# A change to a kernel

A Trainium2 kernel in Tile. Each change is traced through the code before it is run; then its result is given, and at the end why.

## The inputs

The reference program's inputs, by name, type and shape:

~~~text
x: float32 [4, 256, 256]
fside_BxSxS_0: float32 [4, 256, 256]
cond_512: float32 [4, 64]
L0_cond_w: float32 [256]
L0_cond_u: float32 [256]
L0_attn_w_qkv: float32 [256, 8192]
L0_attn_w_z: float32 [256, 4096]
L0_attn_w_b: float32 [256, 32]
L0_attn_w_a: float32 [256, 32]
L0_attn_conv_w: float32 [8192, 4]
L0_attn_dt_bias: float32 [32]
L0_attn_a_log: float32 [32]
L0_attn_norm_w: float32 [128]
L0_attn_w_out: float32 [4096, 256]
L0_cond2_w: float32 [256]
L0_cond2_u: float32 [256]
L0_ffn_gate_w: float32 [64, 256]
L0_ffn_gate_bias: float32 [64]
L0_ffn_w1: float32 [64, 64, 256]
L0_ffn_w2: float32 [64, 256, 64]
L0_ffn_shared_up: float32 [256, 256]
L0_ffn_shared_down: float32 [256, 256]
L1_cond_w: float32 [256]
L1_cond_u: float32 [256]
L1_attn_W_in: float32 [1024, 256]
L1_attn_conv_w: float32 [512, 512]
L1_attn_W_x: float32 [160, 512]
L1_attn_W_dt: float32 [512, 128]
L1_attn_b_dt: float32 [512]
L1_attn_D: float32 [512]
L1_attn_W_out: float32 [256, 512]
L1_cond2_w: float32 [256]
L1_cond2_u: float32 [256]
L1_ffn_w_router: float32 [256, 8]
L1_ffn_w_fc: float32 [8, 256, 256]
L1_ffn_w_proj: float32 [8, 256, 256]
~~~

## The kernel

This version passes the check below. Parts that the changes do not touch are left out, as marked.

~~~python
from contextlib import ExitStack
import numpy as np
import concourse.bass as bass
import concourse.tile as tile
from concourse import mybir
from concourse._compat import with_exitstack
F32 = mybir.dt.float32
AF = mybir.ActivationFunctionType
ALU = mybir.AluOpType
AX = mybir.AxisListType
PSUM = bass.MemoryType.PSUM
P = 128
B, T, C = 4, 256, 256
NTOK = B * T
NH = 16
BIG = 3.0e38
KM, LT, IDENT, SL = range(4)
def _constants():
# ... lines 19 to 22 left out
    m[:, LT] = r <= c
# ... lines 24 to 32 stand in the diff
    return np.ascontiguousarray(np.broadcast_to(m[None], (P, 8, 8)))
# ... lines 34 to 38 left out
def _all(a):
    return np.ascontiguousarray(np.broadcast_to(a[None], (P, *a.shape)))
def _lay_out(i):
# ... lines 42 to 48 stand in the diff
    wu = [i[f"{n}_{v}"] for n in ("L0_cond", "L0_cond2", "L1_cond", "L1_cond2") for v in "wu"]
    d["wu"] = np.ascontiguousarray(np.stack(wu).reshape(4, 2, 2, P).transpose(3, 0, 1, 2))
# ... lines 51 to 58 left out
    wz = _rows(i["L0_attn_w_z"]).reshape(P, 2, NH, 256)
    d["wz"] = np.ascontiguousarray(wz.transpose(2, 0, 1, 3))
    wo = i["L0_attn_w_out"].reshape(NH, 2, P, C)
# ... lines 62 to 84 left out
def _over(ap, axis, n):
    ap = ap.unsqueeze(axis)
    shape = list(ap.shape)
    shape[axis] = n
    return ap.to_broadcast(shape)
# ... lines 90 to 100 left out
            setattr(self, name, Ordered(tc, getattr(tc.nc, name)))
# ... lines 102 to 108 stand in the diff
            self.slots.made += 1
    def __call__(self):
        if self.tile is None:
            self.tile = self.pool.tile(
                self.shape, F32, name=self.name, tag=self.tag, bufs=self.bufs
            )
# ... lines 115 to 131 stand in the diff
        o.before, o.after, o.bufs = set(), [], []
        o.order = n = len(self.ops)
        for accesses, write in ((r, False), (w, True)):
            for at in accesses:
                buf, parts = at if isinstance(at, tuple) else (at, None)
                for other, its, wrote in buf.history:
                    if (write or wrote) and (parts is None or its is None or parts & its):
                        o.before.add(other)
                if write and parts is None:
                    buf.history.clear()
# ... lines 142 to 152 stand in the diff
    def urgency(self):
        latest = [0.0] * len(self.ops)
        for o in reversed(self.ops):
            ends = [latest[i] - self.hop(o, self.ops[i]) for i in o.after]
            if o.due is not None:
                ends.append(o.due)
            latest[o.order] = min(ends) - o.cost
        return latest
    def place(self, o):
        t = 0.0
        for buf in o.bufs:
            if buf.placed:
                continue
            slots, spare = buf.slots, 0
# ... lines 167 to 169 left out
            else:
# ... lines 171 to 188 stand in the diff
                rest.pop()
            self.base = latest[rest[-1]]
            for e, ops in waiting.items():
                starts = []
                for o in ops:
                    place = self.place(o)
# ... lines 195 to 210 left out
                    if at <= first
# ... lines 212 to 254 stand in the diff
    return 0.16 + 0.00104 * n
def _pool(n):
    return 0.1 + 0.0023 * n
# ... lines 258 to 283 stand in the diff
        R = self.buf([P, 32, 32], "Rt", 1)
# ... lines 285 to 358 stand in the diff
                            u.wo()[:, v, cc * P : cc * P + P],
                            u.oT()[:, v, :],
# ... lines 361 to 378 stand in the diff
            "SP",
            0.1,
            lambda: p.e.sync.dma_start(out=to(), in_=p.t[name][self.h]),
            [],
            [to],
            late=3.0,
        )
        return to
    def four(self, x, n):
        return x[self.s][:, n, 2 * self.h : 2 * self.h + 2, :].rearrange("p v b -> p (v b)")
    def problems(self, ps, lhsT, rhs, transpose=False):
        e = self.p.e
        for q in range(4):
            o = ps()[:, q * P : q * P + P]
            if transpose:
                e.tensor.transpose(o, lhsT(q), rhs(q))
            else:
                e.tensor.matmul(o, lhsT(q), rhs(q), start=True, stop=True)
    def convolved(self, w, at, ci, name):
# ... lines 398 to 404 stand in the diff
                    ps(),
                    w()[:, k, at * P : at * P + P],
                    p.act[s][:, k, :],
                    start=k == 0,
                    stop=k == 1,
# ... lines 410 to 416 stand in the diff
            lambda: e.scalar.activation(acc(), psv(), AF.Copy, scale=p.convw[:, ci, 3:4]),
# ... lines 418 to 420 left out
        for d in (1, 2, 3):
            def tap(d=d):
                to = acc()[:, :, d:]
# ... lines 424 to 433 left out
    def products(self):
        p, s, h = self.p, self.s, self.h
        e, op = p.e, p.tape.op
# ... lines 437 to 443 stand in the diff
                def emit(n=n, j=j, acc=acc):
                    e.scalar.activation(
                        kq[n]()[:, :, j, :], acc()[:, :, n * P : n * P + P], AF.Silu
                    )
                op("ACT", _act(256), emit, [acc], [(kq[n], {j})], table="silu")
# ... lines 449 to 455 stand in the diff
                    e.tensor.matmul(
                        ps()[:, b * 256 : b * 256 + 256],
                        kq[n]()[:, b, 0, :],
                        kq[n]()[:, b].rearrange("p j d -> p (j d)"),
# ... lines 460 to 466 stand in the diff
                    ps().rearrange("p (b j d) -> p b j d", b=2, j=2),
                    _over(p.consts[:, KM : LT + 1, :], 1, 2),
                    ALU.mult,
                )
# ... lines 471 to 477 stand in the diff
                for n in range(2):
# ... lines 479 to 485 stand in the diff
                        self.k_tok(), ps()[:, :256].rearrange("p (b d) -> p b d", b=2)
                    )
                op("ACT", _act(256), keep, [ps], [self.k_tok])
            def squares(j=j, ps=ps):
                for q in range(4):
                    e.scalar.activation(
# ... lines 492 to 494 left out
                        accum_out=sums()[:, j, q : q + 1],
# ... lines 496 to 507 stand in the diff
        )
# ... lines 509 to 515 left out
        def weights():
            tt(c(), p.beta[s][:, :, 2 * h : 2 * h + 2, :], _over(ki(), 2, 2), ALU.mult)
# ... lines 518 to 524 stand in the diff
                self.four(p.decE, 0),
                ALU.mult,
# ... lines 527 to 530 left out
        op(
# ... lines 532 to 535 left out
            [self.kn],
        )
# ... lines 538 to 548 stand in the diff
            op("POOL", 1.05, steps, [gate], [slg])
            op(
                "PE",
                _mm(128, 4),
                lambda ps=ps, slg=slg: self.problems(
                    ps, lambda q: slg()[:, q, :], lambda q: p.const(LT)
# ... lines 555 to 560 stand in the diff
                _act(512),
                lambda ps=ps, dec=dec: e.scalar.activation(
# ... lines 563 to 566 left out
                table="exp",
# ... lines 568 to 572 left out
            for j in range(2):
                def masked(n=n, j=j, dec=dec, at=at):
                    to = self.rows(n) if j == 0 else at()
                    tt(
                        to.rearrange("p (v b) d -> p v b d", v=2),
                        dec().rearrange("p (v b) d -> p v b d", v=2),
                        _over(kqm[n]()[:, j], 1, 2),
# ... lines 580 to 586 stand in the diff
    def rows(self, n):
        at = 8 * self.place + 4 * n
        return self.group.X()[:, at : at + 4, :]
    def values(self):
        p, h = self.p, self.h
        e, op = p.e, p.tape.op
        w = self.load("wv")
        self.vo = self.buf([P, 2, 2, 2, P], "vo", 2)
        for v in range(2):
            acc = self.convolved(w, v, 2 * NH + 2 * h + v, f"v{v}")
            op(
                "ACT",
                _act(512),
                lambda acc=acc: e.scalar.activation(acc(), acc(), AF.Silu),
                [],
                [acc],
                table="silu",
            )
            ps = p.ps(f"vt{v}_{self.tag}")
            def turn(acc=acc, ps=ps):
                for n in range(2):
                    for b in range(2):
                        at = (2 * n + b) * P
# ... lines 610 to 616 stand in the diff
                    self.vo()[:, :, v],
                    ps().rearrange("p (n b d) -> p n b d", n=2, b=2),
                    norms.to_broadcast([P, 2, 2, P]),
                    ALU.mult,
                )
            op("DVE", _dve(512), scaled, [ps, self.kn], [(self.vo, {(0, v), (1, v)})])
    def inverse(self):
# ... lines 624 to 630 stand in the diff
            for q in range(8):
                e.tensor.matmul(
                    out[_quarter(i, n), q * n : q * n + n],
                    lhsT[:, q, :],
                    rhs[:, q, :],
                    start=True,
                    stop=True,
                )
        def got(ps, i, n=32):
            return ps()[_quarter(i, n), : 8 * n].rearrange("p (q d) -> p q d", d=n)
        copies = {
            "DVE": (_dve, lambda to, x: e.vector.tensor_copy(to, x)),
# ... lines 643 to 647 left out
        U = self.buf([P, 8, 32], "U", 2)
        for k in range(2):
            i, j = 2 * k, 2 * k + 1
            ps = p.ps(f"lu{k}_{self.tag}")
            op(
                "PE",
                _mm(32, 8),
                lambda i=i, j=j, ps=ps: product(
                    ps(), j, X(i, j), group.Tc()[_quarter(i), at, :]
# ... lines 657 to 662 stand in the diff
            i, j = 2 * k, 2 * k + 1
            ps = p.ps(f"lx{k}_{self.tag}")
# ... lines 665 to 671 left out
            if k == 0:
                op(
                    "DVE",
# ... lines 675 to 693 stand in the diff
        op(
            "PE",
# ... lines 696 to 700 left out
        to = (group.X, self.parts(blocks=[(0, 2)]))
        evict("ACT", 512, lambda: group.X()[:64, at, 64:], ps, 0, 64, to)
    def outputs(self):
        p, s = self.p, self.s
        e, op = p.e, p.tape.op
        vo, kq, gate = self.vo, self.kq[1], p.gateb[s]
        wz = self.load("wz")
        cost = _mm(128, 4)
        def v3(ps):
            return ps().rearrange("p (q d) -> p q d", d=P)
        def vob(n):
            return vo()[:, n].rearrange("p v b d -> p (v b) d")
        def vop(n):
# ... lines 714 to 733 stand in the diff
        def decayed():
            w = self.dc().rearrange("p (v b) -> p v b", v=2).unsqueeze(3)
            e.gpsimd.tensor_tensor(
                kd(), _over(self.k_tok(), 1, 2), w.to_broadcast([P, 2, 2, P]), ALU.mult
# ... lines 738 to 747 stand in the diff
            lambda q: self.attnT[0]()[:, q, :],
            lambda q: vn0()[:, q, :],
# ... lines 750 to 752 left out
        ps = product(
            "ks",
            lambda q: kq()[:, q % 2, 0, :],
# ... lines 756 to 786 stand in the diff
                    for k in range(2):
                        e.tensor.matmul(
                            ps()[:, b * 256 : b * 256 + 256],
                            p.tokens(4 * s + 2 * b + n)[:, k, :],
                            wz()[:, k, :],
# ... lines 792 to 806 stand in the diff
            lambda q: vn1()[:, q, :],
            [self.attnT[1], vn1],
# ... lines 809 to 816 left out
    def normed(self):
        p = self.p
# ... lines 819 to 825 stand in the diff
            def o(n=n):
                return vo()[:, n].rearrange("p v b d -> p (v b) d")
# ... lines 828 to 835 left out
            def root(n=n, rs=rs, flat=flat):
                tt(rs(), rs(), _over(self.eo()[:, 2 * n : 2 * n + 2], 1, 2), ALU.add)
                tt(flat(), flat(), p.neghalf[:, :4], ALU.pow)
# ... lines 839 to 856 stand in the diff
        for v in range(2):
            ps = p.ps(f"ot{v}_{self.tag}")
            def turn(v=v, ps=ps):
                for b in range(2):
                    for n in range(2):
                        at = (2 * b + n) * P
# ... lines 863 to 869 stand in the diff
                lambda v=v, ps=ps: e.scalar.activation(
                    self.oT()[:, v, :], ps(), AF.Copy, scale=p.normw
                ),
# ... lines 873 to 879 stand in the diff
        nc = self.nc
        keep = self.keep = ctx.enter_context(tc.tile_pool(name="keep", bufs=1))
        def load(name, engine=None):
            src = t[name]
            to = keep.tile(list(src.shape), F32, name=f"sb_{name}", tag=name)
            (engine or nc.sync).dma_start(out=to, in_=src)
            return to
# ... lines 887 to 894 left out
        self.xT = [loaded("xT", 0, nc.scalar)]
        self.wba = load("wba", nc.scalar)
        self.dta = load("dta", nc.scalar)
# ... lines 898 to 904 stand in the diff
        self.neghalf = keep.tile([P, 8], F32, name="neghalf", tag="neghalf")
# ... lines 906 to 908 left out
        self.eps = keep.tile([P, 2, 4], F32, name="eps", tag="eps")
# ... lines 910 to 925 stand in the diff
    def buf(self, pool, shape, tag, name, bufs):
        return Buf(self.tape, pool, shape, tag, f"{tag}_{name}", bufs)
# ... lines 928 to 934 stand in the diff
        return self.consts[:, at, :]
    def cond_scalars(self):
        nc, keep = self.nc, self.keep
# ... lines 938 to 951 left out
    def ratio_piece(self, c, cc, b, tape=None):
        s, at = b // 2, b % 2 * T
# ... lines 954 to 956 left out
        else:
# ... lines 958 to 966 stand in the diff
            return Buf(tape, self.scr, [P, T], n, f"{n}_{c}_{cc}_{b}", 1)
        ek, ekv, euk, dv = new("ek"), new("ekv"), new("euk"), new("dv")
        v, tt, act = e.vector, e.gpsimd.tensor_tensor, e.scalar.activation
        op("DVE", 0.5, lambda: v.tensor_scalar_min(ek(), f, 30.0), [], [ek], port=True)
# ... lines 971 to 1009 left out
        op("DVE", 0.5, lambda: v.tensor_scalar_max(den(), den(), 1e-8), [], [den], port=True)
# ... lines 1011 to 1027 left out
    def ratio_pieces(self, c, halves=(0, 1)):
        return [(c, cc, 2 * s + b) for s in halves for b in range(2) for cc in range(2)]
    def conditioned(self, c, s, tape=None):
        direct = tape is None
        if direct:
# ... lines 1033 to 1048 stand in the diff
        keep, scr, e, tape = self.keep, self.scr, self.e, self.tape
        v, act = e.vector, e.scalar.activation
        shape = [P, 2, 32, 2]
        gate = self.gateb[s]
# ... lines 1053 to 1059 left out
        ps = self.ps(f"gates{s}")
# ... lines 1061 to 1075 left out
        def sigmoid():
            for t in range(4):
                act(self.beta[s][:, t % 2, :, t // 2], psv()[:, t, 0, :], AF.Sigmoid)
# ... lines 1079 to 1081 left out
        tape.op("ACT", 0.9, sigmoid, [ps], [gate], table="sigmoid")
# ... lines 1083 to 1089 stand in the diff
            v.scalar_tensor_tensor(ee(), yf, -1.0, yf, ALU.mult, ALU.min)
# ... lines 1091 to 1116 left out
        sums = self.ps(f"decay{s}")
# ... lines 1118 to 1133 left out
    def attention(self):
        tc = self.tc
        self.g, self.beta, self.eG, self.decE, self.eGn = {}, {}, {}, {}, {}
        with ExitStack() as es:
            self.psum = es.enter_context(tc.tile_pool(name="psum", bufs=1, space=PSUM))
            self.up = es.enter_context(tc.tile_pool(name="up", bufs=1))
            for s in range(2):
                for piece in self.ratio_pieces(0, (s,)):
# ... lines 1142 to 1148 stand in the diff
            self.tape.run()
    def linear(self, ps, wT, at, rhs, start=True, stop=True):
        k_n = rhs.shape[1]
        for k in range(k_n):
# ... lines 1153 to 1172 left out
        ps = pool.tile([P, 512], F32, name="logits", tag="tr")
# ... lines 1174 to 1195 left out
        for (cc, half), ps in acc.items():
# ... lines 1197 to 1209 left out
    def experts64(self, between):
        nc, tc, t = self.nc, self.tc, self.t
        with ExitStack() as es:
            fp = es.enter_context(tc.tile_pool(name="fp", bufs=1))
            wp = es.enter_context(tc.tile_pool(name="fw", bufs=3))
# ... lines 1215 to 1217 left out
            def load(name):
                to = fp.tile(list(t[name].shape), F32, name=f"sb_{name}", tag=name)
                nc.sync.dma_start(out=to, in_=t[name])
                return to
# ... lines 1222 to 1308 left out
    def gated_mix(self):
        nc, tc, t = self.nc, self.tc, self.t
        with ExitStack() as es:
            wp = es.enter_context(tc.tile_pool(name="gm", bufs=1))
            psp = es.enter_context(tc.tile_pool(name="gmps", bufs=4, space=PSUM))
            def load(name):
                to = wp.tile(list(t[name].shape), F32, name=f"sb_{name}", tag=name)
                nc.sync.dma_start(out=to, in_=t[name])
                return to
# ... lines 1318 to 1323 left out
                    ps = psp.tile([P, 512], F32, name=f"in{m}{half}", tag="ps")
# ... lines 1325 to 1332 left out
                    ps = psp.tile([P, 512], F32, name=f"mix{m}{half}", tag="ps")
# ... lines 1334 to 1339 left out
                    ps = psp.tile([P, 512], F32, name=f"out{cc}{half}", tag="ps")
                    self.linear(ps, woutT, cc, zs[:, :, cols])
                    self.add_to_x({(cc, half): ps})
    def experts8(self):
        nc, tc, t = self.nc, self.tc, self.t
        with ExitStack() as es:
            fp = es.enter_context(tc.tile_pool(name="ep", bufs=1))
            wp = es.enter_context(tc.tile_pool(name="ew", bufs=3))
# ... lines 1348 to 1394 left out
    def spread(self, c, at, step, halves=(0, 1)):
# ... lines 1396 to 1399 left out
@with_exitstack
# ... lines 1401 to 1406 stand in the diff
# ... lines 1407 to 1429 left out
~~~

## The check

Each version is built for the chip and then run in the instruction-level simulator with its race detector on. The run must end, and the outputs must be finite and agree with the reference within bounds. A version can fail by a data race, a semaphore race, a deadlock, NaN or inf, wrong values, a read of memory that it has not written, or a refusal by the build. The simulator fills memory that was never written with NaN and refuses most reads of bytes that still belong to an earlier tile. Tile gives a tile its slot at its first write; tiles of one tag take their slots in the order in which the code first writes them, while other ready work may be reordered; a deadlock over slots is found when the kernel is built.

## Change 1, to the kernel above

~~~diff
--- before.py
+++ after.py
@@ -24,9 +24,6 @@
     m[:, IDENT] = r == c
     m[:, SL] = r > c
     return m
-def _rows_of_eye():
-    eye = np.eye(32, dtype=np.float32).reshape(16, 2, 32).swapaxes(0, 1)
-    return np.ascontiguousarray(np.tile(eye, (P // 2, 1, 1)).reshape(P, 512))
 def _lower8():
     g = np.arange(8)
     m = (g[None, :] < g[:, None]).astype(np.float32)
@@ -42,7 +39,6 @@
     d = {}
     d["consts"] = _constants()
     d["lower8"] = _lower8()
-    d["eye"] = _rows_of_eye()
     d["xT"] = _halves(_rows(i["x"].reshape(NTOK, C).T))
     d["fT"] = _halves(_rows(i["fside_BxSxS_0"].reshape(NTOK, C).T))
     d["cond"] = _all(i["cond_512"])
@@ -102,7 +98,7 @@
 class Buf:
     def __init__(self, tape, pool, shape, tag, name, bufs, tile=None):
         self.pool, self.shape, self.tag, self.name, self.bufs = pool, shape, tag, name, bufs
-        self.tile, self.history, self.left, self.placed = tile, [], 0, False
+        self.tile, self.history, self.uses = tile, [], 0
         if bufs is not None:
             self.slots = tape.slots.setdefault(tag, Slots(bufs))
             self.turn = self.slots.made
@@ -115,17 +111,17 @@
         return self.tile
 class Slots:
     def __init__(self, bufs):
-        self.free, self.made, self.turn, self.in_turn = [0.0] * bufs, 0, 0, True
+        self.count, self.made, self.in_turn = bufs, 0, True
 class Op:
     __slots__ = (
-        "engine cost late emit before after waits bufs port table due start ready order"
+        "engine cost late emit before after waits bufs new room port table due start end ready order"
     ).split()
 class Tape:
     ENGINES = ("PE", "DVE", "ACT", "POOL", "SP")
     HOP = 0.2
     def __init__(self):
         self.ops, self.slots = [], {}
-    def op(self, engine, cost, emit, r=(), w=(), port=False, table=None, due=None, late=0.0):
+    def op(self, engine, cost, emit, r=(), w=(), port=False, table=None, due=None, late=0.0, to=None):
         o = Op()
         o.engine, o.cost, o.emit, o.late, o.table, o.due = engine, cost, emit, late, table, due
         o.port = port or engine == "POOL"
@@ -142,11 +138,13 @@
                 buf.history.append((n, parts, write))
                 if buf.bufs is not None and buf not in o.bufs:
                     o.bufs.append(buf)
-                    buf.left += 1
+                    buf.uses += 1
+        if to is not None and to not in o.bufs:
+            o.bufs.append(to)
+            to.uses += 1
         o.before.discard(n)
         for i in o.before:
             self.ops[i].after.append(n)
-        o.waits, o.ready, o.start = len(o.before), 0.0, None
         self.ops.append(o)
     def hop(self, a, b):
         return a.late + (self.HOP if a.engine != b.engine else 0.0)
@@ -171,18 +169,23 @@
                 spare = int(min((self.latest[o.order] - self.base) / SPARE, 2.0))
             if len(slots.free) <= spare:
                 return None
-            t = max(t, sorted(slots.free)[spare])
+            t = max(t, sorted(slots.free)[spare][0])
         return t
-    def run(self):
-        latest = self.latest = self.urgency()
+    def plan(self, latest):
+        self.latest = latest
         rest = sorted(range(len(latest)), key=latest.__getitem__, reverse=True)
         free = dict.fromkeys(self.ENGINES, 0.0)
         port, table = 0.0, None
         waiting = {e: [] for e in self.ENGINES}
+        for slots in self.slots.values():
+            slots.free, slots.turn = [(0.0, -1)] * slots.count, 0
         for o in self.ops:
+            o.waits, o.ready, o.start, o.room = len(o.before), 0.0, None, []
+            for buf in o.bufs:
+                buf.left, buf.placed = buf.uses, False
             if not o.waits:
                 waiting[o.engine].append(o)
-        todo = len(self.ops)
+        todo, last = len(self.ops), 0.0
         while todo:
             best = None
             while self.ops[rest[-1]].start is not None:
@@ -212,43 +215,71 @@
                 )
                 best = (most[2], self.ops[most[1]])
             if best is None:
-                raise RuntimeError("no operation can start")
+                return None
             at, o = best
             todo -= 1
             waiting[o.engine].remove(o)
             o.start, end = at, at + o.cost
+            o.new = [buf for buf in o.bufs if not buf.placed]
             if o.table not in (None, table):
                 table = o.table
                 end += LOAD
+            o.end = end
+            last = max(last, end)
             free[o.engine] = end
             if o.port:
                 port = max(port, end)
-            for buf in o.bufs:
-                if not buf.placed:
-                    buf.placed = True
-                    buf.slots.free.remove(min(buf.slots.free))
-                    buf.slots.turn += 1
+            for buf in o.new:
+                buf.placed = True
+                _, was = slot = min(buf.slots.free)
+                buf.slots.free.remove(slot)
+                buf.slots.turn += 1
+                if was >= 0:
+                    o.room.append(was)
             for buf in o.bufs:
                 buf.left -= 1
                 if not buf.left:
-                    buf.slots.free.append(end + o.late + self.HOP)
+                    buf.slots.free.append((end + o.late + self.HOP, o.order))
             for i in o.after:
                 other = self.ops[i]
                 other.waits -= 1
                 other.ready = max(other.ready, end + self.hop(o, other))
                 if not other.waits:
                     waiting[other.engine].append(other)
-        for o in sorted(self.ops, key=lambda o: (o.start, o.order)):
-            o.emit()
+        return last
+    def pushed(self, last):
+        ends = [last] * len(self.ops)
+        latest = [0.0] * len(self.ops)
+        nexts = dict.fromkeys(self.ENGINES, last)
+        for o in sorted(self.ops, key=lambda o: (o.end, o.order), reverse=True):
+            end = min(ends[o.order], nexts[o.engine])
+            at = latest[o.order] = nexts[o.engine] = end - (o.end - o.start)
+            for i in o.before:
+                ends[i] = min(ends[i], at - self.hop(self.ops[i], o))
+            for i in o.room:
+                ends[i] = min(ends[i], at - self.ops[i].late - self.HOP)
+        return latest
+    def run(self):
+        latest, plans = self.urgency(), []
+        for n in range(ROUNDS):
+            last = self.plan(latest)
+            if last is None:
+                break
+            plans.append((last, n, [(o.start, o.order, o.new) for o in self.ops]))
+            latest = self.pushed(last)
+        for _, n, new in sorted(min(plans)[2], key=lambda x: x[:2]):
+            for buf in new:
+                buf()
+            self.ops[n].emit()
 class Now:
     def __init__(self):
         self.slots = {}
     def op(self, engine, cost, emit, *_, **__):
         emit()
-SWITCH, LOAD, SPARE = 6.0, 1.3, 40.0
-UNIT = 40.0
+ROUNDS, SWITCH, LOAD, SPARE, AHEAD, EACH = 6, 6.0, 1.3, 1000.0, 125.0, 20.0
+UNIT = 33.0
 def _mm(n, count=1):
-    return count * {512: 0.86, 256: 0.43, 128: 0.222, 64: 0.17, 32: 0.08}[n]
+    return count * {512: 0.86, 256: 0.43, 128: 0.222, 64: 0.2, 32: 0.112}[n]
 def _act(n):
     return 0.2 + 0.00078 * n
 def _dve(n):
@@ -258,26 +289,30 @@
 def _quarter(i, n=32):
     return slice(n * i, n * i + n)
 class Group:
+    SIZE = 4
     def __init__(self, p, s, g):
-        self.p, self.tag = p, f"{s}_{g}"
-        self.units = [Unit(p, s, 2 * g + i, self, i) for i in range(2)]
-        self.X = self.buf([P, 16, P], "X", 2)
-        self.Tc = self.buf([P, 16, 32], "Tc", 2)
-        self.T64 = p.T64[g % 2]
-        self.due = (s * NH // 2 + g + 1) * 2 * UNIT
-    def buf(self, shape, tag, bufs, pool=None):
-        return self.p.buf(pool or self.p.up, shape, tag, self.tag, bufs)
+        self.p, self.s, self.tag = p, s, f"{s}_{g}"
+        self.units = [Unit(p, s, self.SIZE * g + i, self, i) for i in range(self.SIZE)]
+        self.X = self.buf([P, 32, P], "X", 2)
+        self.Tc = self.buf([P, 32, 32], "Tc", 1)
+        self.T64 = p.T64
+        self.start = (s * NH + self.SIZE * g) * UNIT
+    def buf(self, shape, tag, bufs, pool=None, name=""):
+        return self.p.buf(pool or self.p.up, shape, tag, name + self.tag, bufs)
     def declare(self):
         for u in self.units:
             u.products()
         self.small_inverses()
-        for u in self.units:
-            u.values()
-            u.inverse()
-            u.outputs()
-        for u in self.units:
-            u.normed()
-        self.project()
+        for i in range(0, self.SIZE, 2):
+            two = self.units[i : i + 2]
+            self.diagonals(i)
+            for u in two:
+                u.values()
+                u.inverse()
+                u.outputs()
+            for u in two:
+                u.normed()
+            self.project(two, self.start + (i + 2) * UNIT)
     def small_inverses(self):
         p = self.p
         e, op = p.e, p.tape.op
@@ -285,74 +320,83 @@
         for m in range(4):
             def emit(m=m):
                 at = _quarter(m)
-                block = self.X()[at, :, at].rearrange("p q i -> p i q")
-                e.vector.transpose(R()[at], _over(block, 3, 2))
+                e.vector.transpose(R()[at], self.X()[at, :, at].rearrange("p q i -> p i q"))
             op("DVE", _dve(1024), emit, [self.X], [(R, {m})])
-        X = self.buf([P, 16, 32], "xs", 1, p.psum)
+        X = self.buf([P, 32, 32], "xs", 1, p.psum)
         op(
             "ACT",
-            _act(512),
-            lambda: e.scalar.copy(X().rearrange("p c i -> p (c i)"), p.eye),
+            _act(1024),
+            lambda: e.scalar.copy(X(), R().rearrange("p i j -> p j i")),
+            [R],
+            [X],
+        )
+        for j in range(1, 31):
+            i = 31 - j
+            prod = self.buf([P, 256], "prod", 2)
+            def emit(j=j, i=i, prod=prod):
+                part = prod()[:, : j * i].rearrange("p (c i) -> p c i", i=i)
+                e.vector.tensor_tensor(
+                    part,
+                    X()[:, :j, j : j + 1].to_broadcast([P, j, i]),
+                    _over(R()[:, j + 1 :, j], 1, j),
+                    ALU.mult,
+                )
+                to = X()[:, :j, j + 1 :]
+                e.vector.tensor_tensor(to, to, part, ALU.add)
+            op("DVE", 2 * _dve(j * i), emit, [R], [X, prod])
+        op(
+            "DVE",
+            0.2,
+            lambda: e.vector.memset(X().rearrange("p c i -> p (c i)")[:, ::33], 1.0),
             [],
             [X],
         )
-        for j in range(31):
-            c, i = j // 2 + 1, 31 - j
-            prod = self.buf([P, 136], "prod", 3)
-            def emit(j=j, c=c, i=i, prod=prod):
-                part = prod()[:, : c * i].rearrange("p (c i) -> p c i", i=i)
-                e.vector.tensor_tensor(
-                    part,
-                    X()[:, :c, j : j + 1].to_broadcast([P, c, i]),
-                    _over(R()[:, j + 1 :, j], 1, c),
-                    ALU.mult,
-                )
-                to = X()[:, :c, j + 1 :]
-                e.vector.tensor_tensor(to, to, part, ALU.add)
-            op("DVE", 2 * _dve(c * i), emit, [R], [X, prod])
-        Xc = self.buf([P, 16, 32], "Xc", 1)
+        Xc = self.buf([P, 32, 32], "Rt", 1, name="c")
         op(
             "DVE",
-            _dve(512),
+            _dve(1024),
+            lambda: e.vector.transpose(self.Tc().rearrange("p q c -> p c q"), X()),
+            [X],
+            [self.Tc],
+        )
+        op(
+            "DVE",
+            _dve(1024),
             lambda: e.vector.transpose(
-                self.Tc().rearrange("p q (c t) -> p c q t", t=2), X()
+                Xc().rearrange("p q i -> p i q"), X().rearrange("p c i -> p i c")
             ),
             [X],
-            [self.Tc],
-        )
-        op(
-            "DVE",
-            _dve(512),
-            lambda: e.vector.transpose(
-                Xc().rearrange("p q c -> p (q c)"), self.Tc().rearrange("p q c -> p (q c)")
-            ),
-            [self.Tc],
             [Xc],
         )
         for m in (1, 0, 3, 2):
             at = _quarter(m)
-            if m < 2:
-                op(
-                    "ACT",
-                    _act(512),
-                    lambda at=at: e.scalar.copy(self.T64[0][at, :, at], self.Tc()[at]),
-                    [self.Tc],
-                    [(self.T64[1], {(i, m, m) for i in range(2)})],
-                )
             op(
                 "ACT",
-                _act(512),
+                _act(1024),
                 lambda at=at: e.scalar.copy(self.X()[at, :, at], Xc()[at]),
                 [Xc],
-                [(self.X, {(i, n, m, m) for i in range(2) for n in range(2)})],
-            )
-    def project(self):
-        p, s = self.p, self.units[0].s
+                [(self.X, {(i, n, m, m) for i in range(self.SIZE) for n in range(2)})],
+            )
+    def diagonals(self, i):
+        p = self.p
+        for m in (1, 0):
+            at = _quarter(m)
+            p.tape.op(
+                "ACT",
+                _act(512),
+                lambda at=at: p.e.scalar.copy(
+                    self.T64[0][at, :, at], self.Tc()[at, 8 * i : 8 * i + 16, :]
+                ),
+                [self.Tc],
+                [(self.T64[1], {(j % 2, m, m) for j in (i, i + 1)})],
+            )
+    def project(self, units, due):
+        p, s = self.p, self.s
         e, op = p.e, p.tape.op
         for cc in range(2):
-            ps = p.ps(f"wo{cc}_{self.tag}")
+            ps = p.ps(f"wo{cc}_{units[0].tag}")
             def emit(cc=cc, ps=ps):
-                for i, u in enumerate(self.units):
+                for i, u in enumerate(units):
                     for v in range(2):
                         e.tensor.matmul(
                             ps(),
@@ -361,18 +405,18 @@
                             start=i == 0 and v == 0,
                             stop=i == 1 and v == 1,
                         )
-            op("PE", _mm(512, 4), emit, [x for u in self.units for x in (u.wo, u.oT)], [ps])
+            op("PE", _mm(512, 4), emit, [x for u in units for x in (u.wo, u.oT)], [ps])
             def add(cc=cc, ps=ps):
                 to = p.xT[s][:, cc, :]
                 e.vector.tensor_tensor(to, to, ps(), ALU.add)
-            op("DVE", _dve(512), add, [ps], [(p.xTb[s], {cc})], due=self.due)
+            op("DVE", _dve(512), add, [ps], [(p.xTb[s], {cc})], due=due)
 class Unit:
     def __init__(self, p, s, h, group, place):
         self.p, self.s, self.h, self.group, self.place = p, s, h, group, place
         self.tag = f"{h}_{s}"
     def buf(self, shape, tag, bufs, pool=None, name=None):
         return self.p.buf(pool or self.p.up, shape, tag, f"{name or ''}{self.tag}", bufs)
-    def load(self, name, bufs=2):
+    def load(self, name, bufs=1):
         p = self.p
         to = self.buf([P, 2, 256], name, bufs)
         p.tape.op(
@@ -398,7 +442,7 @@
         p, s = self.p, self.s
         e, op = p.e, p.tape.op
         ps = p.ps(f"cv{name}_{self.tag}")
-        acc = self.buf([P, 2, T], "acc", 4, name=name)
+        acc = self.buf([P, 2, T], "acc" + name[0], {"q": 1, "k": 2, "v": 1}[name[0]], name=name)
         def product():
             for k in range(2):
                 e.tensor.matmul(
@@ -410,7 +454,7 @@
                 )
         def psv():
             return ps().rearrange("p (b t) -> p b t", b=2)
-        op("PE", _mm(512, 2), product, [w, p.actb[s]], [ps])
+        op("PE", _mm(512, 2), product, [w, p.actb[s]], [ps], to=acc)
         op(
             "ACT",
             0.69,
@@ -437,7 +481,7 @@
         ident = p.const(IDENT)
         gate = p.gateb[s]
         w = self.load("wqk")
-        kq = self.kq = [self.buf([P, 2, 2, P], "kq0", 2), self.buf([P, 2, 2, P], "kq1", 3)]
+        kq = self.kq = [self.buf([P, 2, 2, P], "kq0", 2), self.buf([P, 2, 2, P], "kq1", 6)]
         for j, at in ((1, 0), (0, 1)):
             acc = self.convolved(w, at, at * NH + h, "qk"[j == 0])
             for n in range(2):
@@ -449,7 +493,7 @@
         kqm = []
         for n in range(2):
             ps = p.ps(f"gram{n}_{self.tag}")
-            m = self.buf([P, 2, 2, P], "kqm", 4, name=n)
+            m = self.buf([P, 2, 2, P], "kqm", 3, name=n)
             kqm.append(m)
             def gram(n=n, ps=ps):
                 for b in range(2):
@@ -460,7 +504,7 @@
                         start=True,
                         stop=True,
                     )
-            op("PE", _mm(256, 2), gram, [kq[n]], [ps])
+            op("PE", _mm(256, 2), gram, [kq[n]], [ps], to=m)
             def masked(m=m, ps=ps):
                 e.vector.tensor_tensor(
                     m().rearrange("p j b d -> p b j d"),
@@ -471,7 +515,7 @@
             op("DVE", _dve(512), masked, [ps], [m])
         sums = self.buf([P, 2, 4], "sums", 3)
         junk = self.buf([P, P], "junk", 2)
-        self.k_tok = self.buf([P, 2, P], "k_tok", 4)
+        self.k_tok = self.buf([P, 2, P], "k_tok", 6)
         for j in range(2):
             ps = p.ps(f"kt{j}_{self.tag}")
             def turn(j=j, ps=ps):
@@ -479,7 +523,8 @@
                     for b in range(2):
                         at = (2 * n + b) * P
                         e.tensor.transpose(ps()[:, at : at + P], kq[n]()[:, b, j, :], ident)
-            op("PE", 0.44, turn, [(kq[0], {j}), (kq[1], {j})], [ps])
+            to = self.k_tok if j == 0 else sums
+            op("PE", 0.44, turn, [(kq[0], {j}), (kq[1], {j})], [ps], to=to)
             if j == 0:
                 def keep(ps=ps):
                     e.scalar.copy(
@@ -496,12 +541,12 @@
                     )
             op("ACT", 1.95, squares, [ps], [junk, (sums, {j})])
         k2, ki = self.buf([P, 4], "k2", 3), self.buf([P, 2, 2], "ki", 3)
-        c = self.c = self.buf([P, 2, 2, 2], "c", 5)
-        self.kn, self.eo, self.dc = (self.buf([P, 4], x, 5) for x in ("kn", "eo", "dc"))
+        c = self.c = self.buf([P, 2, 2, 2], "c", 7)
+        self.kn, self.eo, self.dc = (self.buf([P, 4], x, 7) for x in ("kn", "eo", "dc"))
         tt = e.gpsimd.tensor_tensor
         op(
             "POOL",
-            0.15,
+            0.2,
             lambda: tt(k2(), sums()[:, 0, :], p.eps[:, 0, :], ALU.add),
             [(sums, {0})],
             [k2],
@@ -518,7 +563,7 @@
         op("POOL", 0.2, weights, [ki, gate], [c])
         op(
             "POOL",
-            0.15,
+            0.2,
             lambda: tt(
                 self.dc(),
                 c()[:, 0].rearrange("p v b -> p (v b)"),
@@ -538,11 +583,11 @@
         def small():
             tt(self.eo(), sums()[:, 1, :], p.eps[:, 0, :], ALU.add)
             tt(self.eo(), self.eo(), p.eps[:, 1, :], ALU.mult)
-        op("POOL", 0.3, small, [(sums, {1})], [self.eo])
+        op("POOL", 0.4, small, [(sums, {1})], [self.eo])
         self.attnT = {}
         for n in range(2):
             slg, dec = self.buf([P, 4, P], "slg", 1, name=n), self.buf([P, 4, P], "dec", 2, name=n)
-            at = self.attnT[n] = self.buf([P, 4, P], "attnT", 6, name=n)
+            at = self.attnT[n] = self.buf([P, 4, P], "attnT", 12, name=n)
             ps = p.ps(f"dec{n}_{self.tag}")
             def steps(n=n, slg=slg):
                 tt(slg(), _over(p.const(SL), 1, 4), _over(self.four(p.g, n), 2, P), ALU.mult)
@@ -555,6 +600,7 @@
                 ),
                 [slg],
                 [ps],
+                to=dec,
             )
             op(
                 "ACT",
@@ -580,7 +626,8 @@
                         ALU.mult,
                     )
                 out = (self.group.X, self.parts(n)) if j == 0 else at
-                op("POOL", 1.28, masked, [dec, kqm[n]], [out])
+                due = self.group.start - AHEAD + self.place * EACH if j == 0 else None
+                op("POOL", 1.28, masked, [dec, kqm[n]], [out], due=due)
     BLOCKS = [(0, 0), (1, 1), (2, 2), (3, 3), (0, 1), (2, 3), (0, 2)]
     def parts(self, *ns, blocks=None):
         return {(self.place, n, *b) for n in ns or (0, 1) for b in blocks or self.BLOCKS}
@@ -610,7 +657,7 @@
                         e.tensor.transpose(
                             ps()[:, at : at + P], acc()[:, b, n * P : n * P + P], p.const(IDENT)
                         )
-            op("PE", 0.44, turn, [acc], [ps])
+            op("PE", 0.44, turn, [acc], [ps], to=self.vo)
             def scaled(v=v, ps=ps):
                 norms = self.kn().rearrange("p (n b) -> p n b", n=2).unsqueeze(3)
                 e.vector.tensor_tensor(
@@ -624,7 +671,8 @@
         p, group = self.p, self.group
         e, op = p.e, p.tape.op
         at = slice(8 * self.place, 8 * self.place + 8)
-        T64 = group.T64[0][:, at, :]
+        two = self.place % 2
+        T64 = group.T64[0][:, 8 * two : 8 * two + 8, :]
         def X(i, j):
             return group.X()[_quarter(i), at, _quarter(j)]
         def product(out, i, lhsT, rhs, n=32):
@@ -657,6 +705,7 @@
                 ),
                 [(group.X, self.parts(blocks=[(i, j)])), group.Tc],
                 [ps],
+                to=U,
             )
             evict(("DVE", "ACT")[k], 256, lambda j=j: U()[_quarter(j)], ps, j, 32, (U, {k}))
         for k in range(2):
@@ -675,19 +724,20 @@
                     _dve(256),
                     lambda ps=ps: e.vector.transpose(T64[32:64, :, :32], got(ps, 0)),
                     [ps],
-                    [(group.T64[1], {(self.place, 1, 0)})],
+                    [(group.T64[1], {(two, 1, 0)})],
                 )
             to = (group.X, self.parts(blocks=[(i, j)]))
             evict(("DVE", "ACT")[k], 256, lambda i=i, j=j: X(i, j), ps, i, 32, to)
         U64 = self.buf([P, 8, 64], "U64", 1)
         ps = p.ps(f"lu64_{self.tag}")
-        halves = {(self.place, i, j) for i, j in ((0, 0), (1, 1), (1, 0))}
+        halves = {(two, i, j) for i, j in ((0, 0), (1, 1), (1, 0))}
         op(
             "PE",
             _mm(64, 8),
             lambda ps=ps: product(ps(), 1, group.X()[:64, at, 64:], T64, 64),
             [(group.X, self.parts(blocks=[(0, 2)])), (group.T64[1], halves)],
             [ps],
+            to=U64,
         )
         evict("DVE", 512, lambda: U64()[64:], ps, 1, 64, U64)
         ps = p.ps(f"lx64_{self.tag}")
@@ -714,20 +764,21 @@
             return (vo, {(n, 0), (n, 1)})
         def four(tag, bufs, name=None):
             return self.buf([P, 4, P], tag, bufs, name=name)
-        def product(name, lhsT, rhs, r):
+        def product(name, lhsT, rhs, r, to=None):
             ps = p.ps(f"{name}_{self.tag}")
-            op("PE", cost, lambda: self.problems(ps, lhsT, rhs), r, [ps])
+            op("PE", cost, lambda: self.problems(ps, lhsT, rhs), r, [ps], to=to)
             return ps
         def copied(to, ps, w):
             op("ACT", _act(512), lambda: e.scalar.copy(to(), v3(ps)), [ps], [w])
         def new_values(n, rhs, r):
+            vn = four("vn", 2, n)
             ps = product(
                 f"vn{n}",
                 lambda q: self.rows(n)[:, q, :],
                 lambda q: rhs()[:, q, :],
                 [(self.group.X, self.parts(n)), r],
-            )
-            vn = four("vn", 2, n)
+                vn,
+            )
             copied(vn, ps, vn)
             return vn
         kd = self.buf([P, 2, 2, P], "kd", 1)
@@ -738,10 +789,10 @@
             )
         op("POOL", 1.05, decayed, [self.k_tok, self.dc], [kd])
         vn0 = new_values(0, lambda: vob(0), vop(0))
+        state = four("state", 1)
         ps = product(
-            "st", lambda q: kd()[:, q // 2, q % 2, :], lambda q: vn0()[:, q, :], [kd, vn0]
-        )
-        state = four("state", 1)
+            "st", lambda q: kd()[:, q // 2, q % 2, :], lambda q: vn0()[:, q, :], [kd, vn0], state
+        )
         copied(state, ps, state)
         ps = product(
             "at0",
@@ -756,31 +807,33 @@
             lambda q: state()[:, q, :],
             [(kq, {0}), state],
         )
-        rest = four("rest", 1)
         def without(ps=ps):
             negated = self.four(p.eGn, 1)
             for q in range(4):
                 e.vector.scalar_tensor_tensor(
-                    rest()[:, q, :],
+                    vob(1)[:, q, :],
                     ps()[:, q * P : q * P + P],
                     negated[:, q : q + 1],
                     vob(1)[:, q, :],
                     ALU.mult,
                     ALU.add,
                 )
-        op("DVE", 4 * 0.34, without, [ps, vop(1), gate], [rest])
+        op("DVE", 4 * 0.34, without, [ps, gate], [vop(1)])
+        qs = four("qs", 1)
         ps = product(
             "qs",
             lambda q: kq()[:, q % 2, 1, :],
             lambda q: state()[:, q, :],
             [(kq, {1}), state],
-        )
-        qs = four("qs", 1)
+            qs,
+        )
         def grown(ps=ps):
             e.vector.tensor_tensor(qs(), v3(ps), _over(self.four(p.eG, 1), 2, P), ALU.mult)
         op("DVE", _dve(512), grown, [ps, gate], [qs])
-        zs = self.zs = self.buf([P, 2, 2, 2, P], "zs", 2)
+        self.zs = []
         for n in range(2):
+            zs = self.buf([P, 2, 2, P], "zs", 3, name=n)
+            self.zs.append(zs)
             ps = p.ps(f"z{n}_{self.tag}")
             def gated(n=n, ps=ps):
                 for b in range(2):
@@ -792,15 +845,15 @@
                             start=k == 0,
                             stop=k == 1,
                         )
-            op("PE", _mm(256, 4), gated, [wz, p.actb[s]], [ps])
-            def silu(n=n, ps=ps):
+            op("PE", _mm(256, 4), gated, [wz, p.actb[s]], [ps], to=zs)
+            def silu(zs=zs, ps=ps):
                 e.scalar.activation(
-                    zs()[:, n].rearrange("p v b d -> p b v d"),
+                    zs().rearrange("p v b d -> p b v d"),
                     ps().rearrange("p (b v d) -> p b v d", b=2, v=2),
                     AF.Silu,
                 )
-            op("ACT", _act(512), silu, [ps], [(zs, {n})], table="silu")
-        vn1 = new_values(1, rest, rest)
+            op("ACT", _act(512), silu, [ps], [zs], table="silu")
+        vn1 = new_values(1, lambda: vob(1), vop(1))
         ps = product(
             "at1",
             lambda q: self.attnT[1]()[:, q, :],
@@ -819,7 +872,7 @@
         e, op = p.e, p.tape.op
         vo, zs = self.vo, self.zs
         tt = e.gpsimd.tensor_tensor
-        junk = self.buf([P, P], "junk", 2, name="o")
+        junk = self.buf([P, P], "junko", 1)
         for n in range(2):
             part = (vo, {(n, 0), (n, 1)})
             rs = self.buf([P, 2, 2], "rs", 3, name=n)
@@ -839,18 +892,18 @@
             op("POOL", 1.2, root, [self.eo], [rs])
             op(
                 "POOL",
-                1.0,
+                1.08,
                 lambda o=o, flat=flat: tt(o(), o(), _over(flat(), 2, P), ALU.mult),
                 [rs],
                 [part],
             )
             op(
                 "POOL",
-                1.2,
+                1.3,
                 lambda n=n, o=o: tt(
-                    o(), o(), zs()[:, n].rearrange("p v b d -> p (v b) d"), ALU.mult
+                    o(), o(), zs[n]().rearrange("p v b d -> p (v b) d"), ALU.mult
                 ),
-                [(zs, {n})],
+                [zs[n]],
                 [part],
             )
         self.oT = self.buf([P, 2, 512], "oT", 2)
@@ -863,7 +916,7 @@
                         e.tensor.transpose(
                             ps()[:, at : at + P], vo()[:, n, v, b, :], p.const(IDENT)
                         )
-            op("PE", 0.44, turn, [(vo, {(0, v), (1, v)})], [ps])
+            op("PE", 0.44, turn, [(vo, {(0, v), (1, v)})], [ps], to=self.oT)
             op(
                 "ACT",
                 0.69,
@@ -873,7 +926,7 @@
                 [ps],
                 [(self.oT, {v})],
             )
-        self.wo = self.load("wo")
+        self.wo = self.load("wo", 2)
 class Program:
     def __init__(self, ctx, tc, t):
         self.ctx, self.tc, self.nc, self.t = ctx, tc, tc.nc, t
@@ -898,7 +951,6 @@
         self.consts = load("consts")
         self.convw = load("convw")
         self.normw = load("normw", nc.scalar)
-        self.eye = load("eye", nc.scalar)
         self.fT.append(loaded("fT", 1, nc.sync))
         self.xT.append(loaded("xT", 1, nc.scalar))
         self.act = {}
@@ -910,16 +962,16 @@
         nc.vector.memset(self.eps[:, 0, :], 1e-6)
         nc.vector.memset(self.eps[:, 1, :], 1e-6 * P * P)
         nc.vector.tensor_scalar_mul(self.normw, self.normw, float(P) ** 0.5)
-        self.T64 = [keep.tile([64, 16, 64], F32, name=f"T64{i}", tag=f"T64{i}") for i in range(2)]
-        for to in self.T64:
-            nc.gpsimd.memset(to, 0.0)
+        self.T64 = keep.tile([64, 16, 64], F32, name="T64", tag="T64")
+        nc.gpsimd.memset(self.T64, 0.0)
         self.tape = Tape()
         self.e = Engines(tc)
-        self.T64 = [(to, self.stays(f"T64{i}")) for i, to in enumerate(self.T64)]
-        self.xTb, self.actb, self.gateb = (
-            [self.stays(f"{n}{s}") for s in range(2)] for n in ("xT", "act", "gates")
-        )
-        self.ratio_pool = ctx.enter_context(tc.tile_pool(name="ratio", bufs=4))
+        self.T64 = (self.T64, self.stays("T64"))
+        self.xTb, self.gateb = (
+            [self.stays(f"{n}{s}") for s in range(2)] for n in ("xT", "gates")
+        )
+        self.actb = {}
+        self.ratio_pool = ctx.enter_context(tc.tile_pool(name="ratio", bufs=3))
         self.scr = ctx.enter_context(tc.tile_pool(name="scr", bufs=1))
         self.ratios = {}
         self.cond_scalars()
@@ -928,7 +980,7 @@
     def stays(self, name):
         return Buf(self.tape, None, None, None, name, None)
     def ps(self, name):
-        ps = Buf(self.tape, self.psum, [P, 512], "ps", f"ps_{name}", 7)
+        ps = Buf(self.tape, self.psum, [P, 512], "ps", f"ps_{name}", 6)
         ps.slots.in_turn = False
         return ps
     def const(self, at):
@@ -958,9 +1010,10 @@
             e = self.e
         op = tape.op
         if (c, s) not in self.ratios:
-            self.ratios[c, s] = Buf(
-                tape, self.ratio_pool, [P, 2, 512], "ratio", f"ratio{c}{s}", 4
-            )
+            pool, tag, n = (
+                (self.ratio_pool, "ratio", 3) if c < 2 else (self.late_pool, "late", 4)
+            )
+            self.ratios[c, s] = Buf(tape, pool, [P, 2, 512], tag, f"ratio{c}{s}", n)
         ratio = self.ratios[c, s]
         f = self.fT[s][:, cc, at : at + T]
         def new(n):
@@ -1033,16 +1086,18 @@
             tape, e = Now(), self.nc
         else:
             e = self.e
-        ratio = self.ratios[c, s]
+        ratio = self.actb[s] = self.ratios[c, s]
         for cc in range(2):
-            sig = Buf(tape, self.scr, [P, 512], "sig", f"sig{c}{s}{cc}", 1)
-            def sigmoid(cc=cc, sig=sig):
-                e.scalar.activation(sig(), self.xT[s][:, cc, :], AF.Sigmoid)
-            def product(cc=cc, sig=sig):
-                act = self.act[s] = ratio()
-                e.vector.tensor_tensor(act[:, cc, :], act[:, cc, :], sig(), ALU.mult)
-            tape.op("ACT", 0.6, sigmoid, [(self.xTb[s], {cc})], [sig], table="sigmoid")
-            tape.op("DVE", 1.0, product, [sig], [ratio, self.actb[s]], port=True)
+            for b in range(2):
+                at = slice(b * T, b * T + T)
+                sig = Buf(tape, self.scr, [P, T], ("fwn", "bwn")[b], f"sig{c}{s}{cc}{b}", 1)
+                def sigmoid(cc=cc, at=at, sig=sig):
+                    e.scalar.activation(sig(), self.xT[s][:, cc, at], AF.Sigmoid)
+                def product(cc=cc, at=at, sig=sig):
+                    act = self.act[s] = ratio()
+                    e.vector.tensor_tensor(act[:, cc, at], act[:, cc, at], sig(), ALU.mult)
+                tape.op("ACT", 0.4, sigmoid, [(self.xTb[s], {cc})], [sig], table="sigmoid")
+                tape.op("DVE", 0.5, product, [sig], [ratio], port=True)
     def tokens(self, t):
         return self.act[t // 4][:, :, t % 4 * P : t % 4 * P + P]
     def gates(self, s):
@@ -1083,7 +1138,7 @@
         tape.op("DVE", 0.8, shifted, [ps], [gate])
         yf = flat(y)
         ee, w, d, z = (
-            Buf(tape, scr, [P, 128], n, f"{n}{s}", 1) for n in ("sp_e", "sp_w", "sp_d", "sp_z")
+            Buf(tape, scr, [P, 128], n, f"sp_{n}{s}", 1) for n in ("ek", "ekv", "euk", "dv")
         )
         na = keep.tile([P, 32], F32, name=f"na{s}", tag=f"na{s}")
         def first():
@@ -1142,7 +1197,7 @@
                     self.ratio_piece(*piece, self.tape)
                 self.conditioned(0, s, self.tape)
                 self.gates(s)
-                for g in range(NH // 2):
+                for g in range(NH // Group.SIZE):
                     Group(self, s, g).declare()
             for piece in self.ratio_pieces(1):
                 self.ratio_piece(*piece, self.tape)
@@ -1401,6 +1456,7 @@
 def program(ctx: ExitStack, tc: tile.TileContext, t, out):
     p = Program(ctx, tc, t)
     p.attention()
+    p.late_pool = ctx.enter_context(tc.tile_pool(name="late", bufs=4))
     for half in range(2):
         p.conditioned(1, half)
     p.experts64({**p.spread(2, 1, 1), **p.spread(3, 12, 2)})
~~~

### Trace

1. The hunks in the diff's order:
- `_rows_of_eye` and `d["eye"]` go, later also `self.eye`.
- `Buf` and `Slots` lose planner state; `Op` gains `new room end`; `op` gains `to=`.
- `run` becomes `plan`, `pushed` and a choice among `ROUNDS` plans; constants change.
- `Group` takes four units; X is [P,32,P]; `Tc` and `Rt` have one slot; one `T64` replaces two.
- `small_inverses` seeds PSUM `xs` [P,32,32] from R and drops parity packing; `diagonals` is new; `project` takes a pair.
- Slot counts change: `kq1` 6, `kqm` 3, `k_tok` 6, `attnT` 12, `zs` 3, loads 1, split `acc` tags, `ps` 6.
- `rest` goes and `without` writes `vob(1)`; `zs` is a list; `junko` is new.
- `actb[s]` becomes the ratio Buf; `ratio` has 3 slots and `late` 4; `sig` and the softplus scratch reuse tags.

2. PSUM. `xs` is 32*32*4 = 4096 bytes, two banks, one slot. `ps` is 6 slots of [P,512], six banks. The total is 8 of 8. Only ACT and DVE touch `xs`, in fp32, so no matmul crosses a bank there. The Trainium skill's advanced-details page says one instruction may read several PSUM banks. It states nothing against a write over two, and the tile's 4 KiB is contiguous.

3. Does the new recurrence still invert? R is `transpose(R()[at], self.X()[at, :, at].rearrange("p q i -> p i q"))`, so R[q,i,j] = A[j,q,i], one problem per partition: 32 problems in each of 4 quarters, with R filled for m = 0..3. The seed is X[q,c,i] = R[q,i,c] = A[c,i].
- j=1: part has shape 1×30, from X[0,1]*A[1,2..31], added to X[0,2..].
- j=15: 15×16 = 240 elements, inside `prod`'s 256; j=16 is 16×15 = 240.
- j=30: 30×1.

For row c, the term j=c of the old loop is the seed itself, so starting at c<j is exact. `[::33]` on 1024 elements gives 0,33,...,1023, that is 32 diagonal entries, set to 1 after the loop. No step reads a diagonal.

4. The old seed was an identity; the new one also copies the lower triangle of A. Is it zero? KM's line is left out. The printed users settle it: `rows(n)` feeds whole 128×128 rows to the matmul, while `BLOCKS` has no block below the diagonal, so those entries come only from the masked product and have to be zero already. With an elementwise token mask the same holds inside diagonal blocks.

5. Outputs of the inverse. `Tc().rearrange("p q c -> p c q")` takes Tc[i,q,c] = X[q,c,i]. The second transpose sets Xc[c,q,i] = X[q,c,i], the old meaning. Each DVE tensor_tensor has one PSUM input (`X()` or `to`) and one SBUF input (R or `part`), as the skill's PSUM page demands. `Xc` shares tag `Rt` with one slot: R's last reader is j=30, and Xc's writer depends on X after that, so the slot frees first.

6. T64. Pair i=0 copies `Tc()[at, 0:16]`, pair i=2 copies 16:32, both into slots 0..15. Could pair 2 overwrite blocks pair 1 still reads? The writes carry {(0,m,m),(1,m,m)}, and `lu64` reads `halves` with `two = place % 2`; the history orders write after read. Place 3 maps to 8:16, correct. The (0,1) corner keeps the memset zero.

7. Planner. First trip: `plan` resets `waits`, `left`, `placed`, slots as (0.0,-1). A new Buf takes the earliest slot; its last use returns (end+late+HOP, order). Emission sorts by (start, order), so every reuse is emitted after the last use of the earlier tile. `to=` adds the destination to `o.bufs` and `uses`, so `left` balances and the destination is reserved before the PSUM tile fills. `buf()` only calls `tile()`; the slot still comes at first write. Can several destinations swap between call and write? Tile uses write order, and a reservation lasts from the PE op, so live tiles by emission stay within count.

8. If the first plan returned None, `min(plans)` would raise. Possible traps: six `ps` tiles waiting on something. `vt` waits on `kn`, but `vo` has two slots, so at most four `ps` are held so, leaving two for `kt`. `project` needs two `oT` and two `wo`, both provided. `zs` has three slots for four per pair, yet `normed` of the first unit does not need the second unit's outputs. `acck`, `accq`, `accv` drain in turn. Lines 167-169 and 195-210 are left out, so the search itself is not closed here.

9. `without` now reads and writes `vob(1)` elementwise at equal addresses, with PSUM as the only PSUM input. `new_values(1, lambda: vob(1), vop(1))` reads the same parts after that write. `zs[n]()` in `normed` matches the list.

10. Ratio. (0,0),(0,1),(1,0) fill three slots; (1,1) waits for (0,0), whose uses now include the convolutions and `gated` through `actb[0]`. `conditioned(0,s)` sets `actb[s]` before groups are declared. `late_pool` is set after `attention` and before the spreads of c = 2, 3, whose four ratios fit four slots. The `sig` tags `fwn`, `bwn` hold [P,T], written whole by the sigmoid before the product.

11. SBUF. Attention growth: X +16, `attnT` +12, `kq1` +6, `k_tok` +2, small tags about +1; less loads 6, `Xc` 2, `kqm` 2, `rest` 2, `zs` 2, `eye` 2, T64 4, ratio 4, `sig` 2, softplus 2. Net is about +9 KiB. The `up` pool is about 157 KiB, `ratio` 12, and the printed residents about 30 more; scratch and several resident shapes are left out, so the total cannot be formed, and it lies near 208 KiB.

12. Forecast: arithmetic, tracking and PSUM close. The riskiest new access is the in-place recurrence on the two-bank `xs` seeded from R, closed by `to = X()[:, :j, j + 1 :]` with the later diagonal memset. Left over are space in SBUF, then a planner without a plan, neither shown by a printed line. The version is expected to pass.

Verdict before the run: it passes the check (chance of passing: 74 in 100).

### Result

The version deadlocked.

~~~text
DeadlockException: Deadlock detected!
Tile ratio11_5583 (needed by I-5584, InstTensorScalarPtr from kernel.py::92) is waiting for a slot of tag 'ratio' of pool 'ratio' (bufs=3); all of that tag's slots are held by ratio00_176, ratio01_1319, ratio10_4412.
Tile wqk_4_1_5682 (needed by I-5683, InstDMACopy from kernel.py::92) is waiting for a slot of tag 'wqk' of pool 'up' (bufs=1); all of that tag's slots are held by wqk_3_1_5179.
If the tiles on a line above must be live at the same time, raise bufs= for their tag or give some of them another tag.
  line 1481, in kernel: with tile.TileContext(nc) as tc:
~~~

## Trying a fix

The first line of the message shows ratio11_5583 at I-5584 with all 3 slots held by ratio00_176, ratio01_1319 and ratio10_4412. `plan` frees a slot when `buf.left` reaches zero, and `left` counts tape operations only. The last tape use of ratio10 is its `ratio_piece`; `conditioned(1, half)` uses it after `tape.run()`, through `Now`. The planner therefore likely gives ratio10's slot to ratio11 while attention still has reads of ratio00 to emit. DVE waits at I-5584, and those later reads wait behind it. wqk_4_1_5682, waiting for wqk_3_1_5179, is likely a consequence. The cut to 3 slots set this off; 4 hid it. The count must keep the c = 1 ratios live past the tape. One extra use does so, without a fourth slot.

~~~diff
--- before.py
+++ after.py
@@ -1015,4 +1015,6 @@
             )
             self.ratios[c, s] = Buf(tape, pool, [P, 2, 512], tag, f"ratio{c}{s}", n)
+            if c == 1:
+                self.ratios[c, s].uses += 1
         ratio = self.ratios[c, s]
         f = self.fT[s][:, cc, at : at + T]
~~~

`left` of ratio10 and ratio11 now never reaches zero, so the planner can free only the c = 0 ratios. It places ratio11 after the last tracked convolution or `gated` read of ratio00, which needs nothing from ratio11. Three slots suffice and no SBUF is added. The plan changes, so another slot wait or a space refusal that this deadlock hid may show. No other printed tape tile is used after the run. Chance of passing: 80 in 100.

The patched version passed the check.

The pass confirms that an extra use on the c = 1 ratios removes the deadlock with 3 slots kept, and that a plan is still found. It does not show which reads of ratio00 came late, or why wqk_4_1 waited; the try marks those as likely. The patch cures the fault: the planner's lifetime now matches the tile's. It gives up no part of the change. The patched version was not run on a chip.

## Why change 1 failed

A planner that reuses slots by counted uses may free a slot only when the count covers every user of the tile. Here only `Tape.op` raises `uses`, while `Now.op` runs `emit()` and drops its access lists, so users after the tape have to be added by hand. The rule comes from the code, and the pass after one extra use bears it out. The kernel before the change had four slots for its four ratios with c < 2, so no reuse was planned there.

On a chip. The build stops while the instructions are being ordered, so no program exists and nothing reaches a chip.

The trace in hindsight. Step 7 went wrong: "every reuse is emitted after the last use of the earlier tile". It assumed that `left` counts every use. Step 10 then stated that "(1,1) waits for (0,0)". That is not what the planner enforces: it takes the earliest free slot, and `ratio10` enters `free` after its own pieces.

The printed code showed this. `p.conditioned(1, half)` stands after `p.attention()`, and the change leaves fewer slots than there are ratios with c < 2. Step 10 named the late spreads of c = 2 and 3 but never followed who still reads c = 1.

Step 12 was wrong that tracking closes, since the uses of the c = 1 ratios after the tape are not tracked. It left two doubts, SBUF space and a planner without a plan. The patched version answers both: it alters no allocation, a plan is found, and the check passes.

To carry over. When a change lowers the slot count of a tag whose reuse is planned by counted uses, list every user of each tile, including those emitted outside the planner, and check that the count includes them before trusting a planned release.
